# A change to a kernel

A Trainium2 kernel in raw Bass. Each change is traced through the code before it is run; then its result is given, and at the end why.

## The inputs

The reference program's inputs, by name, type and shape:

~~~text
L0_attn_x: float32 [4, 1024, 256]
L0_attn_Wq: float32 [256, 256]
L0_attn_bq: float32 [256]
L0_attn_Wk: float32 [256, 64]
L0_attn_bk: float32 [64]
L0_attn_Wv: float32 [256, 64]
L0_attn_bv: float32 [64]
L0_attn_Wc: float32 [64, 64]
L0_attn_We: float32 [64, 64]
L0_attn_Wo: float32 [256, 256]
L0_attn_bo: float32 [256]
L0_attn_gamma: float32 [256]
L0_attn_beta: float32 [256]
L0_ffn_W_r: float32 [256, 256]
L0_ffn_W_k: float32 [256, 256]
L0_ffn_W_v: float32 [256, 256]
L0_ffn_mu_r: float32 [256]
L0_ffn_mu_k: float32 [256]
~~~

## The kernel

This version passes the check below. Parts that the changes do not touch are left out, as marked.

~~~python
from contextlib import ExitStack
import concourse.bass as bass
from concourse import mybir
P = 128
ALU = mybir.AluOpType
ACT = mybir.ActivationFunctionType
F32 = mybir.dt.float32
F32R = mybir.dt.float32r
AX_X = mybir.AxisListType.X
LN_EPS = 1e-5
DEN_EPS = 1e-6
def build(nc, x, wq, bq, wk, bk, wv, bv, wc, we, wo, bo, gamma, beta, w_r, w_k, w_v, mu_r, mu_k, out):
    NB, S, D = x.shape
    NC = S // P
    KD = D // P
    G, HD = 4, 16
    KV = G * HD
    HALF = P // 2
    T = NB * P
    assert D == 256 and NB == 4 and KV == wk.shape[1] and NC % 2 == 0
    def chunk_at(dram, start):
        return dram.rearrange("b t d -> b (t d)")[:, bass.ds(start, P * D)].rearrange("b (t d) -> t b d", d=D)
    with ExitStack() as ctx:
        def sb(name, *shape):
            return ctx.enter_context(nc.sbuf_tensor(name, [P, *shape], F32))
        def sem(name):
            return ctx.enter_context(nc.semaphore(name))
        def bank(name):
            return ctx.enter_context(nc.psum_tensor(name, [P, 512], F32))
        ps_x = [bank("ps_x0"), bank("ps_x1")]
        ps_y = [bank("ps_y0"), bank("ps_y1")]
        ps_z = [bank("ps_z0"), bank("ps_z1")]
        ps_w = [bank("ps_w0"), bank("ps_w1")]
# ... lines 34 to 39 left out
        spread_r = ctx.enter_context(nc.sbuf_tensor("spread_r", [P, 2, P], F32R))
# ... lines 41 to 47 left out
        wo_sb = sb("wo_sb", 2, D)
        bq_col, neg_bq, bq_1 = sb("bq_col", 2), sb("neg_bq", 2), sb("bq_1", 2)
        gamma_bc, beta_bc, bo_bc = sb("gamma_bc", D), sb("beta_bc", D), sb("bo_bc", D)
        mu_r_col, mu_k_col = sb("mu_r_col", KD), sb("mu_k_col", KD)
# ... lines 52 to 69 left out
        denT, den, rden, rdenT, rden_bc = sb("denT", T), sb("den", NB, 16), sb("rden", NB, 16), ctx.enter_context(nc.sbuf_tensor("rdenT", [P, T], F32R)), sb("rden_bc", 2, T)
        rden_parts = sb("rden_parts", NB, 2, 16)
        dstate = sb("dstate", NB, 2, P)
        state = [sb(f"state{i}", NB, 2, P) for i in range(2)]
        probs = sb("probs", 2, 2, 512)
        oT = sb("oT", 2, NB, 2, HALF)
        y_tok, t_tok, x2_tok, z_tok = sb("y_tok", NB, D), sb("t_tok", NB, D), sb("x2_tok", NB, D), sb("z_tok", NB, D)
        stats1, mv1, rstd1 = sb("stats1", NB, 6), sb("mv1", NB, 2), sb("rstd1", NB)
        stats2, mv2, rstd2, nbias2 = sb("stats2", NB, 6), sb("mv2", NB, 2), sb("rstd2", NB), sb("nbias2", NB)
        zT = sb("zT", KD, NB, P + 1)
        dz, xr, xk = sb("dz", KD * NB, P), sb("xr", KD, NB, P), sb("xk", KD, NB, P)
        relu_k, k_act = sb("relu_k", 2, T), sb("k_act", 2, T)
        tanh_r, gated, out_tok = sb("tanh_r", 2, 512), sb("gated", 2, 512), sb("out_tok", NB, D)
        kv_in, q_in, ffn_w_in, rows_in = sem("kv_weights_in"), sem("q_weights_in"), sem("ffn_weights_in"), sem("rows_in")
        wq_ready, out_stored = sem("wq_ready"), sem("out_stored")
# ... lines 85 to 89 left out
        s_q_ps, s_nq, s_eq, s_qf = sem("q_ps"), sem("negq"), sem("expq"), sem("qf_ready")
# ... lines 91 to 96 left out
        s_rT_ps, s_rT, s_rb_ps, s_rb = sem("rdenT_ps"), sem("rdenT_ready"), sem("rdenbc_ps"), sem("rdenbc_ready")
        s_sc, s_pr, s_o, s_oT = sem("scores_ps"), sem("probs_ready"), sem("o_ps"), sem("oT_ready")
        s_y_ps, s_y, s_st1, s_rs1, s_t, s_x2 = (
            sem("y_ps"), sem("y_ready"), sem("stats1_done"), sem("rstd1_done"), sem("t_ready"), sem("x2_ready"))
        s_st2, s_rs2, s_nb, s_z = sem("stats2_done"), sem("rstd2_done"), sem("nbias2_ready"), sem("z_ready")
        s_zT_ps, s_zcar, s_zT, s_dz, s_xk, s_xr = (
            sem("zT_ps"), sem("zshift_ready"), sem("zT_ready"), sem("dz_ready"), sem("xk_ready"), sem("xr_ready"))
        s_k_ps, s_rl, s_ka, s_r_ps, s_th, s_v_ps, s_gt, s_out = (
            sem("k_ps"), sem("relu_ready"), sem("kact_ready"), sem("r_ps"), sem("tanh_ready"), sem("v_ps"),
            sem("gated_ready"), sem("out_ready"))
        first = lambda c: isinstance(c, int) and c == 0
        within = lambda c: not isinstance(c, int) or c < NC
        def steps(eng, step, mix_only):
            step(0, 0, False, False)
            step(1, 1, True, False)
            with eng.Fori(0, NC // 2 - 2) as pair:
                step(2 * pair + 2, 0, True, False)
                step(2 * pair + 3, 1, True, False)
            step(NC - 2, 0, True, False)
            step(NC - 1, 1, True, True)
            mix_only(NC - 1, 1)
        block = ctx.enter_context(nc.Block())
        kv_loads = [(wk_in[:], wk.rearrange("(k p) n -> p k n", p=P)), (wv_in[:], wv.rearrange("(k p) n -> p k n", p=P)),
                    (wc_in[0:64, :], wc), (we_in[0:64, :], we),
# ... lines 121 to 130 left out
        KV_IN, Q_IN, FFN_IN, ROWS_IN = (16 * len(part) for part in (kv_loads, q_loads, ffn_loads, row_loads))
        @block.sync
        def _(sp):
# ... lines 134 to 136 left out
            def load_ahead(c, p):
                sp.wait_ge(s_xb, c + 1)
                sp.wait_ge(s_a, 4 * c + 4)
                load(c + 2, p)
            def store(m):
                sp.wait_ge(s_out, 2 * m + 3)
                sp.dma_start(chunk_at(out, m * P * D), out_tok[:]).then_inc(out_stored, 16)
# ... lines 144 to 155 left out
                    load_ahead(2 * pair + i, p)
                    store(2 * pair + i - 1)
            load_ahead(NC - 3, 1)
            for m in range(NC - 4, NC):
                store(m)
            sp.wait_ge(out_stored, 16 * NC + 16)
        @block.gpsimd
        def _(pool):
            links = [0]
            def link(ins):
                links[0] += 1
                ins.then_inc(pool_link, 1)
                pool.wait_ge(pool_link, links[0])
            def rstd(dst, mv, eps, stats_done, stats_value, done, value):
                pool.wait_ge(stats_done, stats_value)
                nc.gpsimd.tensor_tensor(dst[:], mv[:, :, 1], eps[:], ALU.add).then_inc(done, 1)
                pool.wait_ge(done, value)
                nc.gpsimd.tensor_tensor(dst[:], dst[:], neg_half[:], ALU.pow).then_inc(done, 1)
            def norm_x(n):
                rstd(rstd0, mv0, ln_eps, s_st0, 8 * n + 8, s_rs0, 2 * n + 1)
            def add_beta(n, p):
                if not isinstance(n, int) or n >= 2:
                    pool.wait_ge(s_x2, 4 * n - 4)
                nc.gpsimd.tensor_tensor(xb_tok[p][:], x_in[p][:], beta_bc[:].unsqueeze(1).to_broadcast([P, NB, D]),
                                        ALU.add).then_inc(s_xb, 1)
            def add_bo(c, p):
                pool.wait_ge(s_a, 4 * c + 4)
                if not isinstance(c, int) or c >= 2:
                    pool.wait_ge(s_y, 2 * c - 2)
                nc.gpsimd.tensor_tensor(abo_tok[p][:], a_tok[:], bo_bc[:].unsqueeze(1).to_broadcast([P, NB, D]),
                                        ALU.add).then_inc(s_ab, 1)
            def mix_norms(m):
                rstd(rstd1, mv1, ln_eps, s_st1, 8 * m + 8, s_rs1, 2 * m + 1)
                rstd(rstd2, mv2, ln_eps, s_st2, 8 * m + 8, s_rs2, 2 * m + 1)
            def finish(m):
                pool.wait_ge(out_stored, 16 * m + 16)
                for i in range(2):
                    pool.wait_ge(s_gt, 2 * m + i + 2)
                    nc.gpsimd.tensor_tensor(out_tok[:, 2 * i:2 * i + 2, :],
                                            gated[:, i].rearrange("p (b d) -> p b d", b=2),
                                            x2_tok[:, 2 * i:2 * i + 2, :], ALU.add).then_inc(s_out, 1)
            def states(n, p):
                pool.wait_ge(s_dS, n + 1)
                if not first(n):
                    pool.wait_ge(s_next, n)
                nc.gpsimd.tensor_tensor(state[p][:, :, 1, :], state[p][:, :, 0, :], dstate[:, :, 0, :],
                                        ALU.add).then_inc(s_mid, 1)
                nc.gpsimd.tensor_tensor(state[1 - p][:, :, 0, :], state[p][:, :, 0, :], dstate[:, :, 1, :],
                                        ALU.add).then_inc(s_next, 1)
            def step(c, p, mix, last):
                if mix:
                    mix_norms(c - 1)
                if not last:
                    add_bo(c + 1, 1 - p)
                    add_beta(c + 1, 1 - p)
                    states(c + 1, 1 - p)
                if within(c + 2):
                    norm_x(c + 2)
                if mix:
                    finish(c - 1)
            def mix_only(m, p):
                mix_norms(m)
                finish(m)
            link(nc.gpsimd.memset(ident[:], 0.0))
            link(nc.gpsimd.affine_select(out=ident[:], in_=ident[:], compare_op=ALU.not_equal, fill=1.0, base=0,
                                         pattern=[[-1, P]], channel_multiplier=1))
# ... lines 222 to 257 left out
            add_bo(0, 0)
            add_beta(0, 0)
            states(0, 0)
            steps(pool, step, mix_only)
        @block.tensor
        def _(pe):
            mm, tr = nc.tensor.matmul, nc.tensor.transpose
            def transpose_a(n):
                pe.wait_ge(s_a, 4 * n + 4)
                if not first(n):
                    pe.wait_ge(s_ks, 4 * n)
                for k in range(KD):
                    for b in range(NB):
                        last = tr(ps_x[k][:, b * P:(b + 1) * P], a_tok[:, b, k * P:(k + 1) * P], ident[:])
                    last.then_inc(s_aT_ps, 1)
            def queries(n, a):
                if a == 0:
                    pe.wait_ge(s_aT, 2 * n + 2)
                for k in range(KD):
                    last = mm(ps_x[a][:, :], wq_sb[:, k, a, :], aT[:, k, :], start=(k == 0), stop=(k == KD - 1))
                last.then_inc(s_q_ps, 1)
            def keys_values(n, bank):
                for b in range(NB):
                    for k in range(KD):
                        last = mm(bank[:, b * P:(b + 1) * P], aT[:, k, b * P:(b + 1) * P], wkv_sb[:, k, :],
                                  start=(k == 0), stop=(k == KD - 1))
                last.then_inc(s_kv_ps, 1)
            def out_projection(m, i):
                if i == 0:
                    pe.wait_ge(s_oT, 2 * m + 2)
                pe.wait_ge(s_gt, 2 * m + 1)
                for b in (2 * i, 2 * i + 1):
                    for a in range(2):
                        last = mm(ps_w[i][:, (b % 2) * D:(b % 2 + 1) * D], oT[:, a, b, :, :], wo_sb[:, a, :],
                                  start=(a == 0), stop=(a == 1))
                last.then_inc(s_y_ps, 1)
            def key_sums(n):
                pe.wait_ge(s_kf, 2 * n + 2)
                if not first(n):
                    pe.wait_ge(s_rb, 2 * n)
                for b in range(NB):
                    last = tr(ps_x[0][:, b * P:(b + 1) * P], kf[:, b * G:(b + 1) * G, :, :], ident[:])
                last.then_inc(s_kT_ps, 1)
                for b in range(NB):
                    last = mm(ps_x[1][:, b * P:(b + 1) * P], kf[:, b * G:(b + 1) * G, :, :], tri[:], start=True, stop=True)
                last.then_inc(s_ks_ps, 1)
            def state_increments(n):
                pe.wait_ge(s_kf, 2 * n + 2)
                pe.wait_ge(s_kv, 5 * n + 5)
                if not first(n):
                    pe.wait_ge(s_pr, 8 * n)
                for b in range(NB):
                    last = mm(ps_z[1][:, b * P:(b + 1) * P], kf[:, b * G:(b + 1) * G, :, :], v_half[:, b, :, :],
                              start=True, stop=True)
                last.then_inc(s_dS_ps, 1)
# ... lines 313 to 351 left out
            def denominators(c):
                pe.wait_ge(s_prod, c + 1)
                if not first(c):
                    pe.wait_ge(s_y, 2 * c)
                for a in range(2):
                    last = mm(ps_w[0][32 * a:32 * a + 32, :], head_ones[:], prod[:, a, :], start=True, stop=True)
                last.then_inc(s_den_ps, 1)
            def denominators_by_token(c):
                pe.wait_ge(s_denT, c + 1)
                for b in range(NB):
                    last = tr(ps_w[1][:, b * P:(b + 1) * P], denT[:, b * P:(b + 1) * P], ident[:])
                last.then_inc(s_dtok_ps, 1)
            def reciprocals(c):
                pe.wait_ge(s_rden, c + 1)
                for b in range(NB):
                    last = tr(ps_w[0][0:32, b * P:(b + 1) * P], rden_parts[:, b, :, :], ident[:])
                last.then_inc(s_rT_ps, 1)
            def spread_reciprocals(c, last_chunk):
                if not last_chunk:
                    pe.wait_ge(s_kv, 5 * c + 7)
                pe.wait_ge(s_rT, c + 1)
                for a in range(2):
                    mm(ps_x[a][:, :], spread_r[0:32, a, :], rdenT[0:32, :], start=True, stop=True).then_inc(s_rb_ps, 1)
            def transpose_z(m, c):
                pe.wait_ge(s_z, 4 * m + 4)
                if c is not None:
                    pe.wait_ge(s_rT, c + 1)
                for k in range(KD):
                    for b in range(NB):
                        last = tr(ps_w[k][:, b * P:(b + 1) * P], z_tok[:, b, k * P:(k + 1) * P], ident[:])
                    last.then_inc(s_zT_ps, 1)
            def mix_k(m):
                pe.wait_ge(s_xk, 2 * m + 2)
                for n in range(2):
                    for k in range(KD):
                        last = mm(ps_w[n][:, :], wkT[:, k, n * P:(n + 1) * P], xk[:, k, :, :], start=(k == 0),
                                  stop=(k == KD - 1))
                    last.then_inc(s_k_ps, 1)
            def mix_r(m, c):
                pe.wait_ge(s_xr, 2 * m + 2)
                if c is None:
                    pe.wait_ge(s_rb, 2 * m + 2)
                    pe.wait_ge(s_th, 2 * m)
                elif c == NC - 1 if isinstance(c, int) else False:
                    pe.wait_ge(s_rb, 2 * c + 2)
# ... lines 397 to 404 left out
            def mix_v(m):
                pe.wait_ge(s_ka, 2 * m + 2)
                for b in range(NB):
                    for k in range(KD):
                        last = mm(ps_w[b // 2][:, (b % 2) * D:(b % 2 + 1) * D], k_act[:, k, b * P:(b + 1) * P],
                                  wvT[:, k, :], start=(k == 0), stop=(k == KD - 1))
                    if b % 2:
                        last.then_inc(s_v_ps, 1)
            def step(c, p, mix, last):
                scores(c, p, 0)
                if mix:
                    out_projection(c - 1, 0)
                if not last:
                    transpose_a(c + 1)
                scores(c, p, 1)
                if mix:
                    out_projection(c - 1, 1)
                outputs(c, p, 0)
                denominators(c)
                scores(c, p, 2)
                if not last:
                    queries(c + 1, 0)
                outputs(c, p, 1)
                if not last:
                    queries(c + 1, 1)
                denominators_by_token(c)
                scores(c, p, 3)
                outputs(c, p, 2)
                reciprocals(c)
                if not last:
                    pe.wait_ge(s_qf, 2 * c + 4)
                    keys_values(c + 1, ps_x[0])
                if mix:
                    transpose_z(c - 1, c)
                outputs(c, p, 3)
                spread_reciprocals(c, last)
                if not last:
                    state_increments(c + 1)
                    key_sums(c + 1)
                if mix:
                    mix_k(c - 1)
                    mix_r(c - 1, c)
                    mix_v(c - 1)
            def mix_only(m, p):
                out_projection(m, 0)
                out_projection(m, 1)
                transpose_z(m, None)
                mix_k(m)
                mix_r(m, None)
                mix_v(m)
            pe.wait_ge(pool_const, 1)
            pe.wait_ge(kv_in, KV_IN)
            tr(ps_z[0][0:64, 0:64], wc_in[0:64, :], ident[0:64, 0:64])
# ... lines 458 to 490 left out
            pe.wait_ge(prep_sb, 4)
            pe.wait_ge(rows_in, ROWS_IN)
            pe.wait_ge(dve_const, 2)
            steps(pe, step, mix_only)
        @block.scalar
        def _(act):
            def copy(dst, src, **kw):
                return nc.scalar.activation(dst, src, ACT.Copy, **kw)
            def a_out(n):
                for k in range(KD):
                    act.wait_ge(s_aT_ps, 2 * n + k + 1)
                    copy(aT[:, k, :], ps_x[k][:, :]).then_inc(s_aT, 1)
            def queries(n):
                for a in range(2):
                    act.wait_ge(s_q_ps, 2 * n + a + 1)
                    nc.scalar.activation(eq[:, a, :], ps_x[a][:, :], ACT.Relu, bias=neg_bq[:, a:a + 1],
                                         scale=-1.0).then_inc(s_nq, 1)
                for a in range(2):
                    act.wait_ge(s_nq, 2 * n + a + 1)
                    nc.scalar.activation(eq[:, a, :], eq[:, a, :], ACT.Exp, scale=-1.0).then_inc(s_eq, 1)
            def keys(n):
                act.wait_ge(s_kv, 5 * n + 1)
                nc.scalar.activation(ek[:], kb[:], ACT.Exp).then_inc(s_ek, 1)
            def key_sums(n):
                act.wait_ge(s_kT_ps, n + 1)
                for j in range(2):
                    copy(kfT[:, j, :], ps_x[0][:, :], scale=row_mask[:, j:j + 1]).then_inc(s_kT, 1)
                act.wait_ge(s_ks_ps, n + 1)
                if not first(n):
                    act.wait_ge(s_carry, n)
                for b in range(NB):
                    nc.scalar.activation(ksum[:, b * P:(b + 1) * P], ps_x[1][:, b * P:(b + 1) * P], ACT.Identity,
                                         bias=ksum_carry[:, b:b + 1]).then_inc(s_ks, 1)
                act.wait_ge(s_ks, 4 * n + 4)
                copy(ksum_carry[:], ksum[:].rearrange("p (b t) -> p b t", b=NB)[:, :, P - 1]).then_inc(s_carry, 1)
            def step(c, p, mix, last):
                if not last:
                    a_out(c + 1)
                act.wait_ge(s_den_ps, c + 1)
                copy(denT[0:64, :], ps_w[0][0:64, :]).then_inc(s_denT, 1)
                if not last:
                    queries(c + 1)
                if mix:
                    normalise_z(c - 1)
                act.wait_ge(s_rT_ps, c + 1)
                copy(rdenT[0:32, :], ps_w[0][0:32, :]).then_inc(s_rT, 1)
                if not last:
                    keys(c + 1)
                if mix:
                    shift_z(c - 1)
                for a in range(2):
                    act.wait_ge(s_rb_ps, 2 * c + a + 1)
                    copy(rden_bc[:, a, :], ps_x[a][:, :]).then_inc(s_rb, 1)
                if not last:
                    key_sums(c + 1)
                if mix:
                    channel(c - 1)
            def normalise_z(m):
                act.wait_ge(s_rs2, 2 * m + 2)
                act.wait_ge(s_nb, m + 1)
                for b in range(NB):
                    nc.scalar.activation(z_tok[:, b, :], x2_tok[:, b, :], ACT.Identity, bias=nbias2[:, b:b + 1],
                                         scale=rstd2[:, b:b + 1]).then_inc(s_z, 1)
            def shift_z(m):
                copy(zT[:, :, :, 0], zT[:, :, :, P]).then_inc(s_zcar, 1)
                act.wait_ge(s_zcar, m + 1)
                if not first(m):
                    act.wait_ge(s_xr, 2 * m)
                for k in range(KD):
                    act.wait_ge(s_zT_ps, 2 * m + k + 1)
                    copy(zT[:, k, :, 1:P + 1], ps_w[k][:, :].rearrange("p (b t) -> p b t", b=NB)).then_inc(s_zT, 1)
            def channel(m):
                for n in range(2):
                    act.wait_ge(s_k_ps, 2 * m + n + 1)
                    nc.scalar.activation(relu_k[:, n, :], ps_w[n][:, :], ACT.Relu).then_inc(s_rl, 1)
                for i in range(2):
                    act.wait_ge(s_r_ps, 2 * m + i + 1)
                    nc.scalar.activation(tanh_r[:, i, :], ps_x[i][:, :], ACT.Tanh, scale=0.5).then_inc(s_th, 1)
            def mix_only(m, p):
                normalise_z(m)
                shift_z(m)
                channel(m)
            with nc.allow_non_contiguous_dma(reason="bias and mixing vectors, one element a partition"):
                for dst, src in q_loads:
                    act.dma_start(dst, src).then_inc(q_in, 16)
# ... lines 576 to 595 left out
            copy(wvT[:].rearrange("p k n -> p (k n)"), ps_y[1][:, :], scale=0.5).then_inc(prep_sb, 1)
            act.wait_ge(pool_const, 2)
            key_sums(0)
            steps(act, step, mix_only)
        @block.vector
        def _(dve):
            V = nc.vector
# ... lines 603 to 605 left out
            def row_stats(src, stats, mv, done, c):
                for b in range(NB):
                    V.bn_stats(stats[:, b, :], src[:, b, :]).then_inc(done, 1)
                dve.wait_ge(done, 8 * c + NB)
                V.memset(wait_carrier[:], 0.0)
                for b in range(NB):
                    V.bn_aggr(mv[:, b, :], stats[:, b, :]).then_inc(done, 1)
            def norm_x(c, p):
                dve.wait_ge(x_loaded[p], 8 * c + (16 if p == 0 else 8))
                row_stats(x_in[p], stats0, mv0, s_st0, c)
            def norm_x_scale(c, p):
                dve.wait_ge(s_st0, 8 * c + 8)
                dve.wait_ge(s_rs0, 2 * c + 2)
                if not first(c):
                    dve.wait_ge(s_aT_ps, 2 * c)
                    dve.wait_ge(s_ab, c)
                for b in range(NB):
                    V.tensor_scalar(a_tok[:, b, :], x_in[p][:, b, :], mv0[:, b, 0:1], rstd0[:, b:b + 1], ALU.subtract,
                                    ALU.mult).then_inc(s_a, 1)
# ... lines 625 to 643 left out
            def queries(n, p):
                for a in range(2):
                    dve.wait_ge(s_eq, 2 * n + a + 1)
                    V.scalar_tensor_tensor(out=qf[p][:, a, :], in0=ps_x[a][:, :], scalar=bq_1[:, a:a + 1],
                                           in1=eq[:, a, :], op0=ALU.add, op1=ALU.max).then_inc(s_qf, 1)
            def add_residual(m, p, i):
                if i == 0:
                    dve.wait_ge(s_ab, m + 1)
                dve.wait_ge(s_y_ps, 2 * m + i + 1)
                V.tensor_tensor(y_tok[:, 2 * i:2 * i + 2, :], ps_w[i][:, :].rearrange("p (b d) -> p b d", b=2),
                                abo_tok[p][:, 2 * i:2 * i + 2, :], ALU.add).then_inc(s_y, 1)
                if i == 1:
                    dve.wait_ge(s_y, 2 * m + 2)
                    row_stats(y_tok, stats1, mv1, s_st1, m)
            def state_increment(c):
                dve.wait_ge(s_dS_ps, c + 1)
                if not first(c):
                    dve.wait_ge(s_next, c)
                V.tensor_tensor(dstate[:].rearrange("p b u (g j d) -> p (b u g) j d", g=G, j=2),
                                ps_z[1][:, :].rearrange("p (r d) -> p r d", d=HD).unsqueeze(2).to_broadcast([P, 32, 2, HD]),
                                head_rep[:].rearrange("p r (g j d) -> p (r g) j d", g=G, j=2),
                                ALU.mult).then_inc(s_dS, 1)
            def denominator_terms(c, p):
                dve.wait_ge(s_ks, 4 * c + 4)
                dve.wait_ge(s_qf, 2 * c + 2)
                V.tensor_tensor(prod[:], qf[p][:], ksum[:].unsqueeze(1).to_broadcast([P, 2, T]), ALU.mult).then_inc(s_prod, 1)
            def mask(c, b):
                if not (first(c) and b < 2):
                    dve.wait_ge(s_o, 4 * c + b - 1)
                for z in range(2):
                    dve.wait_ge(s_sc, 16 * c + 4 * b + z + 3)
                    V.tensor_tensor(probs[:, b % 2, z, :].rearrange("p (r s) -> p r s", s=HALF),
                                    ps_z[z][:, :].rearrange("p (r s) -> p r s", s=HALF),
                                    causal[:].unsqueeze(1).to_broadcast([P, 8, HALF]), ALU.mult).then_inc(s_pr, 1)
            def second_residual(m, p):
                dve.wait_ge(s_st1, 8 * m + 8)
                for b in range(NB):
                    V.scalar_tensor_tensor(out=t_tok[:, b, :], in0=y_tok[:, b, :], scalar=mv1[:, b, 0:1], in1=gamma_bc[:],
                                           op0=ALU.subtract, op1=ALU.mult).then_inc(s_t, 1)
                dve.wait_ge(s_rs1, 2 * m + 2)
                dve.wait_ge(s_xb, m + 1)
                dve.wait_ge(s_out, 2 * m + 1)
                for b in range(NB):
                    dve.wait_ge(s_t, 4 * m + b + 1)
                    V.scalar_tensor_tensor(out=x2_tok[:, b, :], in0=t_tok[:, b, :], scalar=rstd1[:, b:b + 1],
                                           in1=xb_tok[p][:, b, :], op0=ALU.mult, op1=ALU.add).then_inc(s_x2, 1)
            def second_stats(m):
                dve.wait_ge(s_x2, 4 * m + 4)
                row_stats(x2_tok, stats2, mv2, s_st2, m)
            def second_bias(m):
                dve.wait_ge(s_st2, 8 * m + 8)
                dve.wait_ge(s_rs2, 2 * m + 2)
                V.scalar_tensor_tensor(out=nbias2[:], in0=mv2[:, :, 0], scalar=-1.0, in1=rstd2[:], op0=ALU.mult,
                                       op1=ALU.mult).then_inc(s_nb, 1)
            def reciprocal(c):
                dve.wait_ge(s_dtok_ps, c + 1)
                V.tensor_scalar(den[:].rearrange("p b (a n) -> p b a n", a=2),
                                ps_w[1][:, :].rearrange("p (b a n) -> p b a n", b=NB, a=4)[:, :, 0:2, 0:8],
                                DEN_EPS, None, ALU.add).then_inc(s_den, 1)
                dve.wait_ge(s_den, c + 1)
                V.reciprocal(rden[:], den[:]).then_inc(s_rparts, 1)
                dve.wait_ge(s_rparts, 2 * c + 1)
                V.tensor_copy(rden_parts[:, :, 0, :].bitcast(F32R), rden[:]).then_inc(s_rparts, 1)
                dve.wait_ge(s_rparts, 2 * c + 2)
                V.tensor_tensor(rden_parts[:, :, 1, :], rden[:], rden_parts[:, :, 0, :], ALU.subtract).then_inc(s_rden, 1)
            def divide(c):
                dve.wait_ge(s_o, 4 * c + 4)
                dve.wait_ge(s_rb, 2 * c + 2)
                for u in range(2):
                    V.tensor_tensor(oT[:, :, :, u, :], ps_y[u][:, :].rearrange("p (b a s) -> p a b s", b=NB, a=2),
                                    rden_bc[:].rearrange("p a (b u s) -> p a b u s", b=NB, u=2)[:, :, :, u, :],
                                    ALU.mult).then_inc(s_oT, 1)
            def token_difference(m):
                dve.wait_ge(s_zT, 2 * m + 2)
                now, before = zT[:, :, :, 1:P + 1], zT[:, :, :, 0:P]
                V.tensor_tensor(dz[:], now.rearrange("p k b t -> p (k b) t"), before.rearrange("p k b t -> p (k b) t"),
                                ALU.subtract).then_inc(s_dz, 1)
            def token_shift(m):
                dve.wait_ge(s_dz, m + 1)
                for dst, mu, done in ((xk, mu_k_col, s_xk), (xr, mu_r_col, s_xr)):
                    for k in range(KD):
                        V.scalar_tensor_tensor(out=dst[:, k], in0=dz[:, k * NB:(k + 1) * NB, :], scalar=mu[:, k:k + 1],
                                               in1=zT[:, k, :, 0:P], op0=ALU.mult, op1=ALU.add).then_inc(done, 1)
            def square_k(m):
                for i in range(2):
                    dve.wait_ge(s_rl, 2 * m + i + 1)
                    V.tensor_tensor(k_act[:, i], relu_k[:, i], relu_k[:, i], ALU.mult).then_inc(s_ka, 1)
            def gate(m):
                for i in range(2):
                    dve.wait_ge(s_th, 2 * m + i + 1)
                    dve.wait_ge(s_v_ps, 2 * m + i + 1)
                    V.scalar_tensor_tensor(out=gated[:, i, :], in0=tanh_r[:, i, :], scalar=1.0, in1=ps_w[i][:, :],
                                           op0=ALU.add, op1=ALU.mult).then_inc(s_gt, 1)
            def step(c, p, mix, last):
                denominator_terms(c, p)
                mask(c, 0)
                if mix:
                    add_residual(c - 1, 1 - p, 0)
                mask(c, 1)
                if mix:
                    add_residual(c - 1, 1 - p, 1)
                if mix:
                    second_residual(c - 1, 1 - p)
                    second_stats(c - 1)
                mask(c, 2)
                if mix:
                    second_bias(c - 1)
                reciprocal(c)
                if not last:
                    queries(c + 1, 1 - p)
                mask(c, 3)
                if not last:
                    keys_values(c + 1, 1 - p, ps_x[0])
                if mix:
                    token_difference(c - 1)
                    token_shift(c - 1)
                divide(c)
                if not last:
                    state_increment(c + 1)
                if within(c + 2):
                    norm_x(c + 2, p)
                if mix:
                    square_k(c - 1)
                if within(c + 2):
                    norm_x_scale(c + 2, p)
                if mix:
                    gate(c - 1)
            def mix_only(m, p):
                add_residual(m, p, 0)
                add_residual(m, p, 1)
                second_residual(m, p)
                second_stats(m)
                second_bias(m)
                token_difference(m)
                token_shift(m)
                square_k(m)
                gate(m)
            norm_x(0, 0)
            dve.wait_ge(pool_const, 1)
            for j in range(2):
# ... lines 784 to 799 left out
            norm_x_scale(1, 1)
            dve.wait_ge(rows_in, ROWS_IN)
            state_increment(0)
            steps(dve, step, mix_only)
_INS = ['L0_attn_x', 'L0_attn_Wq', 'L0_attn_bq', 'L0_attn_Wk', 'L0_attn_bk', 'L0_attn_Wv', 'L0_attn_bv', 'L0_attn_Wc',
        'L0_attn_We', 'L0_attn_Wo', 'L0_attn_bo', 'L0_attn_gamma', 'L0_attn_beta', 'L0_ffn_W_r', 'L0_ffn_W_k',
        'L0_ffn_W_v', 'L0_ffn_mu_r', 'L0_ffn_mu_k']
def kernel(**inputs):
# ... lines 808 to 813 left out
    for name in _INS:
        a = _np.ascontiguousarray(inputs[name])
        arrays[f"in_{name}_dram"] = a
        args.append(nc.dram_tensor(f"in_{name}_dram", a.shape, _mybir.dt.from_np(a.dtype), kind="ExternalInput").ap())
    args.append(nc.dram_tensor("out_dram", inputs['L0_attn_x'].shape, _mybir.dt.float32, kind="ExternalOutput").ap())
# ... lines 819 to 822 left out
~~~

## The check

Each version is built for the chip and then run in the instruction-level simulator with its race detector on. The run must end, and the outputs must be finite and agree with the reference within bounds. A version can fail by a data race, a semaphore race, a deadlock, NaN or inf, wrong values, a read of memory that it has not written, or a refusal by the build. The simulator fills memory that was never written with NaN and refuses most reads of bytes that still belong to an earlier tile.

## Change 1, to the kernel above

~~~diff
--- before.py
+++ after.py
@@ -73,7 +73,8 @@
         state = [sb(f"state{i}", NB, 2, P) for i in range(2)]
         probs = sb("probs", 2, 2, 512)
         oT = sb("oT", 2, NB, 2, HALF)
-        y_tok, t_tok, x2_tok, z_tok = sb("y_tok", NB, D), sb("t_tok", NB, D), sb("x2_tok", NB, D), sb("z_tok", NB, D)
+        y_tok, t_tok, z_tok = sb("y_tok", NB, D), sb("t_tok", NB, D), sb("z_tok", NB, D)
+        x2_tok = [sb(f"x2_tok{i}", NB, D) for i in range(2)]
         stats1, mv1, rstd1 = sb("stats1", NB, 6), sb("mv1", NB, 2), sb("rstd1", NB)
         stats2, mv2, rstd2, nbias2 = sb("stats2", NB, 6), sb("mv2", NB, 2), sb("rstd2", NB), sb("nbias2", NB)
         zT = sb("zT", KD, NB, P + 1)
@@ -106,15 +107,14 @@
             sem("gated_ready"), sem("out_ready"))
         first = lambda c: isinstance(c, int) and c == 0
         within = lambda c: not isinstance(c, int) or c < NC
-        def steps(eng, step, mix_only):
-            step(0, 0, False, False)
-            step(1, 1, True, False)
+        def steps(eng, step, finale):
+            step(0, 0, False)
+            step(1, 1, True)
             with eng.Fori(0, NC // 2 - 2) as pair:
-                step(2 * pair + 2, 0, True, False)
-                step(2 * pair + 3, 1, True, False)
-            step(NC - 2, 0, True, False)
-            step(NC - 1, 1, True, True)
-            mix_only(NC - 1, 1)
+                step(2 * pair + 2, 0, True)
+                step(2 * pair + 3, 1, True)
+            step(NC - 2, 0, True)
+            finale(NC - 1, 1)
         block = ctx.enter_context(nc.Block())
         kv_loads = [(wk_in[:], wk.rearrange("(k p) n -> p k n", p=P)), (wv_in[:], wv.rearrange("(k p) n -> p k n", p=P)),
                     (wc_in[0:64, :], wc), (we_in[0:64, :], we),
@@ -156,9 +156,13 @@
                     load_ahead(2 * pair + i, p)
                     store(2 * pair + i - 1)
             load_ahead(NC - 3, 1)
-            for m in range(NC - 4, NC):
+            for m in range(NC - 4, NC - 1):
                 store(m)
-            sp.wait_ge(out_stored, 16 * NC + 16)
+            for i in range(2):
+                sp.wait_ge(s_out, 2 * NC + i)
+                sp.dma_start(chunk_at(out, (NC - 1) * P * D)[:, 2 * i:2 * i + 2, :],
+                             out_tok[:, 2 * i:2 * i + 2, :]).then_inc(out_stored, 16)
+            sp.wait_ge(out_stored, 16 * NC + 32)
         @block.gpsimd
         def _(pool):
             links = [0]
@@ -187,13 +191,13 @@
             def mix_norms(m):
                 rstd(rstd1, mv1, ln_eps, s_st1, 8 * m + 8, s_rs1, 2 * m + 1)
                 rstd(rstd2, mv2, ln_eps, s_st2, 8 * m + 8, s_rs2, 2 * m + 1)
-            def finish(m):
+            def finish(m, p):
                 pool.wait_ge(out_stored, 16 * m + 16)
                 for i in range(2):
                     pool.wait_ge(s_gt, 2 * m + i + 2)
                     nc.gpsimd.tensor_tensor(out_tok[:, 2 * i:2 * i + 2, :],
                                             gated[:, i].rearrange("p (b d) -> p b d", b=2),
-                                            x2_tok[:, 2 * i:2 * i + 2, :], ALU.add).then_inc(s_out, 1)
+                                            x2_tok[p][:, 2 * i:2 * i + 2, :], ALU.add).then_inc(s_out, 1)
             def states(n, p):
                 pool.wait_ge(s_dS, n + 1)
                 if not first(n):
@@ -202,20 +206,21 @@
                                         ALU.add).then_inc(s_mid, 1)
                 nc.gpsimd.tensor_tensor(state[1 - p][:, :, 0, :], state[p][:, :, 0, :], dstate[:, :, 1, :],
                                         ALU.add).then_inc(s_next, 1)
-            def step(c, p, mix, last):
+            def step(c, p, mix):
                 if mix:
                     mix_norms(c - 1)
-                if not last:
-                    add_bo(c + 1, 1 - p)
-                    add_beta(c + 1, 1 - p)
-                    states(c + 1, 1 - p)
+                add_bo(c + 1, 1 - p)
+                add_beta(c + 1, 1 - p)
+                states(c + 1, 1 - p)
                 if within(c + 2):
                     norm_x(c + 2)
                 if mix:
-                    finish(c - 1)
-            def mix_only(m, p):
-                mix_norms(m)
-                finish(m)
+                    finish(c - 1, 1 - p)
+            def finale(c, p):
+                mix_norms(c - 1)
+                mix_norms(c)
+                finish(c - 1, 1 - p)
+                finish(c, p)
             link(nc.gpsimd.memset(ident[:], 0.0))
             link(nc.gpsimd.affine_select(out=ident[:], in_=ident[:], compare_op=ALU.not_equal, fill=1.0, base=0,
                                          pattern=[[-1, P]], channel_multiplier=1))
@@ -258,7 +263,7 @@
             add_bo(0, 0)
             add_beta(0, 0)
             states(0, 0)
-            steps(pool, step, mix_only)
+            steps(pool, step, finale)
         @block.tensor
         def _(pe):
             mm, tr = nc.tensor.matmul, nc.tensor.transpose
@@ -282,13 +287,14 @@
                         last = mm(bank[:, b * P:(b + 1) * P], aT[:, k, b * P:(b + 1) * P], wkv_sb[:, k, :],
                                   start=(k == 0), stop=(k == KD - 1))
                 last.then_inc(s_kv_ps, 1)
-            def out_projection(m, i):
+            def out_projection(m, i, banks):
                 if i == 0:
                     pe.wait_ge(s_oT, 2 * m + 2)
-                pe.wait_ge(s_gt, 2 * m + 1)
+                if banks is ps_w:
+                    pe.wait_ge(s_gt, 2 * m + 1)
                 for b in (2 * i, 2 * i + 1):
                     for a in range(2):
-                        last = mm(ps_w[i][:, (b % 2) * D:(b % 2 + 1) * D], oT[:, a, b, :, :], wo_sb[:, a, :],
+                        last = mm(banks[i][:, (b % 2) * D:(b % 2 + 1) * D], oT[:, a, b, :, :], wo_sb[:, a, :],
                                   start=(a == 0), stop=(a == 1))
                 last.then_inc(s_y_ps, 1)
             def key_sums(n):
@@ -366,15 +372,17 @@
                 for b in range(NB):
                     last = tr(ps_w[0][0:32, b * P:(b + 1) * P], rden_parts[:, b, :, :], ident[:])
                 last.then_inc(s_rT_ps, 1)
-            def spread_reciprocals(c, last_chunk):
-                if not last_chunk:
+            def spread_reciprocals(c):
+                if c != NC - 1 if isinstance(c, int) else True:
                     pe.wait_ge(s_kv, 5 * c + 7)
                 pe.wait_ge(s_rT, c + 1)
                 for a in range(2):
                     mm(ps_x[a][:, :], spread_r[0:32, a, :], rdenT[0:32, :], start=True, stop=True).then_inc(s_rb_ps, 1)
             def transpose_z(m, c):
                 pe.wait_ge(s_z, 4 * m + 4)
-                if c is not None:
+                if c is None:
+                    pe.wait_ge(s_gt, 2 * m + 1)
+                else:
                     pe.wait_ge(s_rT, c + 1)
                 for k in range(KD):
                     for b in range(NB):
@@ -390,7 +398,6 @@
             def mix_r(m, c):
                 pe.wait_ge(s_xr, 2 * m + 2)
                 if c is None:
-                    pe.wait_ge(s_rb, 2 * m + 2)
                     pe.wait_ge(s_th, 2 * m)
                 elif c == NC - 1 if isinstance(c, int) else False:
                     pe.wait_ge(s_rb, 2 * c + 2)
@@ -410,48 +417,62 @@
                                   wvT[:, k, :], start=(k == 0), stop=(k == KD - 1))
                     if b % 2:
                         last.then_inc(s_v_ps, 1)
-            def step(c, p, mix, last):
+            def step(c, p, mix):
                 scores(c, p, 0)
                 if mix:
-                    out_projection(c - 1, 0)
-                if not last:
-                    transpose_a(c + 1)
+                    out_projection(c - 1, 0, ps_w)
+                transpose_a(c + 1)
                 scores(c, p, 1)
                 if mix:
-                    out_projection(c - 1, 1)
+                    out_projection(c - 1, 1, ps_w)
                 outputs(c, p, 0)
                 denominators(c)
                 scores(c, p, 2)
-                if not last:
-                    queries(c + 1, 0)
+                queries(c + 1, 0)
                 outputs(c, p, 1)
-                if not last:
-                    queries(c + 1, 1)
+                queries(c + 1, 1)
                 denominators_by_token(c)
                 scores(c, p, 3)
                 outputs(c, p, 2)
                 reciprocals(c)
-                if not last:
-                    pe.wait_ge(s_qf, 2 * c + 4)
-                    keys_values(c + 1, ps_x[0])
+                pe.wait_ge(s_qf, 2 * c + 4)
+                keys_values(c + 1, ps_x[0])
                 if mix:
                     transpose_z(c - 1, c)
                 outputs(c, p, 3)
-                spread_reciprocals(c, last)
-                if not last:
-                    state_increments(c + 1)
-                    key_sums(c + 1)
+                spread_reciprocals(c)
+                state_increments(c + 1)
+                key_sums(c + 1)
                 if mix:
                     mix_k(c - 1)
                     mix_r(c - 1, c)
                     mix_v(c - 1)
-            def mix_only(m, p):
-                out_projection(m, 0)
-                out_projection(m, 1)
-                transpose_z(m, None)
-                mix_k(m)
-                mix_r(m, None)
-                mix_v(m)
+            def finale(c, p):
+                scores(c, p, 0)
+                out_projection(c - 1, 0, ps_w)
+                scores(c, p, 1)
+                out_projection(c - 1, 1, ps_w)
+                outputs(c, p, 0)
+                denominators(c)
+                scores(c, p, 2)
+                outputs(c, p, 1)
+                denominators_by_token(c)
+                scores(c, p, 3)
+                outputs(c, p, 2)
+                reciprocals(c)
+                transpose_z(c - 1, c)
+                outputs(c, p, 3)
+                spread_reciprocals(c)
+                mix_k(c - 1)
+                pe.wait_ge(s_pr, 8 * c + 8)
+                out_projection(c, 0, ps_z)
+                out_projection(c, 1, ps_z)
+                mix_r(c - 1, c)
+                mix_v(c - 1)
+                transpose_z(c, None)
+                mix_k(c)
+                mix_r(c, None)
+                mix_v(c)
             pe.wait_ge(pool_const, 1)
             pe.wait_ge(kv_in, KV_IN)
             tr(ps_z[0][0:64, 0:64], wc_in[0:64, :], ident[0:64, 0:64])
@@ -491,7 +512,7 @@
             pe.wait_ge(prep_sb, 4)
             pe.wait_ge(rows_in, ROWS_IN)
             pe.wait_ge(dve_const, 2)
-            steps(pe, step, mix_only)
+            steps(pe, step, finale)
         @block.scalar
         def _(act):
             def copy(dst, src, **kw):
@@ -523,33 +544,45 @@
                                          bias=ksum_carry[:, b:b + 1]).then_inc(s_ks, 1)
                 act.wait_ge(s_ks, 4 * n + 4)
                 copy(ksum_carry[:], ksum[:].rearrange("p (b t) -> p b t", b=NB)[:, :, P - 1]).then_inc(s_carry, 1)
-            def step(c, p, mix, last):
-                if not last:
-                    a_out(c + 1)
+            def denominators(c):
                 act.wait_ge(s_den_ps, c + 1)
                 copy(denT[0:64, :], ps_w[0][0:64, :]).then_inc(s_denT, 1)
-                if not last:
-                    queries(c + 1)
-                if mix:
-                    normalise_z(c - 1)
+            def reciprocals(c):
                 act.wait_ge(s_rT_ps, c + 1)
                 copy(rdenT[0:32, :], ps_w[0][0:32, :]).then_inc(s_rT, 1)
-                if not last:
-                    keys(c + 1)
-                if mix:
-                    shift_z(c - 1)
+            def spread_reciprocals(c):
                 for a in range(2):
                     act.wait_ge(s_rb_ps, 2 * c + a + 1)
                     copy(rden_bc[:, a, :], ps_x[a][:, :]).then_inc(s_rb, 1)
-                if not last:
-                    key_sums(c + 1)
+            def step(c, p, mix):
+                a_out(c + 1)
+                denominators(c)
+                queries(c + 1)
+                if mix:
+                    normalise_z(c - 1, 1 - p)
+                reciprocals(c)
+                keys(c + 1)
+                if mix:
+                    shift_z(c - 1)
+                spread_reciprocals(c)
+                key_sums(c + 1)
                 if mix:
                     channel(c - 1)
-            def normalise_z(m):
+            def finale(c, p):
+                denominators(c)
+                normalise_z(c - 1, 1 - p)
+                reciprocals(c)
+                shift_z(c - 1)
+                spread_reciprocals(c)
+                channel(c - 1)
+                normalise_z(c, p)
+                shift_z(c)
+                channel(c)
+            def normalise_z(m, p):
                 act.wait_ge(s_rs2, 2 * m + 2)
                 act.wait_ge(s_nb, m + 1)
                 for b in range(NB):
-                    nc.scalar.activation(z_tok[:, b, :], x2_tok[:, b, :], ACT.Identity, bias=nbias2[:, b:b + 1],
+                    nc.scalar.activation(z_tok[:, b, :], x2_tok[p][:, b, :], ACT.Identity, bias=nbias2[:, b:b + 1],
                                          scale=rstd2[:, b:b + 1]).then_inc(s_z, 1)
             def shift_z(m):
                 copy(zT[:, :, :, 0], zT[:, :, :, P]).then_inc(s_zcar, 1)
@@ -566,10 +599,6 @@
                 for i in range(2):
                     act.wait_ge(s_r_ps, 2 * m + i + 1)
                     nc.scalar.activation(tanh_r[:, i, :], ps_x[i][:, :], ACT.Tanh, scale=0.5).then_inc(s_th, 1)
-            def mix_only(m, p):
-                normalise_z(m)
-                shift_z(m)
-                channel(m)
             with nc.allow_non_contiguous_dma(reason="bias and mixing vectors, one element a partition"):
                 for dst, src in q_loads:
                     act.dma_start(dst, src).then_inc(q_in, 16)
@@ -596,7 +625,7 @@
             copy(wvT[:].rearrange("p k n -> p (k n)"), ps_y[1][:, :], scale=0.5).then_inc(prep_sb, 1)
             act.wait_ge(pool_const, 2)
             key_sums(0)
-            steps(act, step, mix_only)
+            steps(act, step, finale)
         @block.vector
         def _(dve):
             V = nc.vector
@@ -646,11 +675,11 @@
                     dve.wait_ge(s_eq, 2 * n + a + 1)
                     V.scalar_tensor_tensor(out=qf[p][:, a, :], in0=ps_x[a][:, :], scalar=bq_1[:, a:a + 1],
                                            in1=eq[:, a, :], op0=ALU.add, op1=ALU.max).then_inc(s_qf, 1)
-            def add_residual(m, p, i):
+            def add_residual(m, p, i, banks):
                 if i == 0:
                     dve.wait_ge(s_ab, m + 1)
                 dve.wait_ge(s_y_ps, 2 * m + i + 1)
-                V.tensor_tensor(y_tok[:, 2 * i:2 * i + 2, :], ps_w[i][:, :].rearrange("p (b d) -> p b d", b=2),
+                V.tensor_tensor(y_tok[:, 2 * i:2 * i + 2, :], banks[i][:, :].rearrange("p (b d) -> p b d", b=2),
                                 abo_tok[p][:, 2 * i:2 * i + 2, :], ALU.add).then_inc(s_y, 1)
                 if i == 1:
                     dve.wait_ge(s_y, 2 * m + 2)
@@ -682,14 +711,15 @@
                                            op0=ALU.subtract, op1=ALU.mult).then_inc(s_t, 1)
                 dve.wait_ge(s_rs1, 2 * m + 2)
                 dve.wait_ge(s_xb, m + 1)
-                dve.wait_ge(s_out, 2 * m + 1)
+                if not first(m):
+                    dve.wait_ge(s_out, 2 * m - 1)
                 for b in range(NB):
                     dve.wait_ge(s_t, 4 * m + b + 1)
-                    V.scalar_tensor_tensor(out=x2_tok[:, b, :], in0=t_tok[:, b, :], scalar=rstd1[:, b:b + 1],
+                    V.scalar_tensor_tensor(out=x2_tok[p][:, b, :], in0=t_tok[:, b, :], scalar=rstd1[:, b:b + 1],
                                            in1=xb_tok[p][:, b, :], op0=ALU.mult, op1=ALU.add).then_inc(s_x2, 1)
-            def second_stats(m):
+            def second_stats(m, p):
                 dve.wait_ge(s_x2, 4 * m + 4)
-                row_stats(x2_tok, stats2, mv2, s_st2, m)
+                row_stats(x2_tok[p], stats2, mv2, s_st2, m)
             def second_bias(m):
                 dve.wait_ge(s_st2, 8 * m + 8)
                 dve.wait_ge(s_rs2, 2 * m + 2)
@@ -718,48 +748,46 @@
                 now, before = zT[:, :, :, 1:P + 1], zT[:, :, :, 0:P]
                 V.tensor_tensor(dz[:], now.rearrange("p k b t -> p (k b) t"), before.rearrange("p k b t -> p (k b) t"),
                                 ALU.subtract).then_inc(s_dz, 1)
-            def token_shift(m):
+            def token_shift(m, dst, mu, done):
                 dve.wait_ge(s_dz, m + 1)
-                for dst, mu, done in ((xk, mu_k_col, s_xk), (xr, mu_r_col, s_xr)):
-                    for k in range(KD):
-                        V.scalar_tensor_tensor(out=dst[:, k], in0=dz[:, k * NB:(k + 1) * NB, :], scalar=mu[:, k:k + 1],
-                                               in1=zT[:, k, :, 0:P], op0=ALU.mult, op1=ALU.add).then_inc(done, 1)
+                for k in range(KD):
+                    V.scalar_tensor_tensor(out=dst[:, k], in0=dz[:, k * NB:(k + 1) * NB, :], scalar=mu[:, k:k + 1],
+                                           in1=zT[:, k, :, 0:P], op0=ALU.mult, op1=ALU.add).then_inc(done, 1)
+            for_k, for_r = (xk, mu_k_col, s_xk), (xr, mu_r_col, s_xr)
             def square_k(m):
                 for i in range(2):
                     dve.wait_ge(s_rl, 2 * m + i + 1)
                     V.tensor_tensor(k_act[:, i], relu_k[:, i], relu_k[:, i], ALU.mult).then_inc(s_ka, 1)
             def gate(m):
+                dve.wait_ge(s_out, 2 * m + 1)
                 for i in range(2):
                     dve.wait_ge(s_th, 2 * m + i + 1)
                     dve.wait_ge(s_v_ps, 2 * m + i + 1)
                     V.scalar_tensor_tensor(out=gated[:, i, :], in0=tanh_r[:, i, :], scalar=1.0, in1=ps_w[i][:, :],
                                            op0=ALU.add, op1=ALU.mult).then_inc(s_gt, 1)
-            def step(c, p, mix, last):
+            def step(c, p, mix):
                 denominator_terms(c, p)
                 mask(c, 0)
                 if mix:
-                    add_residual(c - 1, 1 - p, 0)
+                    add_residual(c - 1, 1 - p, 0, ps_w)
                 mask(c, 1)
                 if mix:
-                    add_residual(c - 1, 1 - p, 1)
-                if mix:
+                    add_residual(c - 1, 1 - p, 1, ps_w)
                     second_residual(c - 1, 1 - p)
-                    second_stats(c - 1)
+                    second_stats(c - 1, 1 - p)
                 mask(c, 2)
                 if mix:
                     second_bias(c - 1)
                 reciprocal(c)
-                if not last:
-                    queries(c + 1, 1 - p)
+                queries(c + 1, 1 - p)
                 mask(c, 3)
-                if not last:
-                    keys_values(c + 1, 1 - p, ps_x[0])
+                keys_values(c + 1, 1 - p, ps_x[0])
                 if mix:
                     token_difference(c - 1)
-                    token_shift(c - 1)
+                    token_shift(c - 1, *for_k)
+                    token_shift(c - 1, *for_r)
                 divide(c)
-                if not last:
-                    state_increment(c + 1)
+                state_increment(c + 1)
                 if within(c + 2):
                     norm_x(c + 2, p)
                 if mix:
@@ -768,16 +796,34 @@
                     norm_x_scale(c + 2, p)
                 if mix:
                     gate(c - 1)
-            def mix_only(m, p):
-                add_residual(m, p, 0)
-                add_residual(m, p, 1)
-                second_residual(m, p)
-                second_stats(m)
-                second_bias(m)
-                token_difference(m)
-                token_shift(m)
-                square_k(m)
-                gate(m)
+            def finale(c, p):
+                denominator_terms(c, p)
+                mask(c, 0)
+                add_residual(c - 1, 1 - p, 0, ps_w)
+                mask(c, 1)
+                add_residual(c - 1, 1 - p, 1, ps_w)
+                second_residual(c - 1, 1 - p)
+                mask(c, 2)
+                second_stats(c - 1, 1 - p)
+                reciprocal(c)
+                mask(c, 3)
+                second_bias(c - 1)
+                token_difference(c - 1)
+                token_shift(c - 1, *for_k)
+                divide(c)
+                token_shift(c - 1, *for_r)
+                square_k(c - 1)
+                add_residual(c, p, 0, ps_z)
+                add_residual(c, p, 1, ps_z)
+                second_residual(c, p)
+                second_stats(c, p)
+                gate(c - 1)
+                second_bias(c)
+                token_difference(c)
+                token_shift(c, *for_k)
+                token_shift(c, *for_r)
+                square_k(c)
+                gate(c)
             norm_x(0, 0)
             dve.wait_ge(pool_const, 1)
             for j in range(2):
@@ -800,7 +846,7 @@
             norm_x_scale(1, 1)
             dve.wait_ge(rows_in, ROWS_IN)
             state_increment(0)
-            steps(dve, step, mix_only)
+            steps(dve, step, finale)
 _INS = ['L0_attn_x', 'L0_attn_Wq', 'L0_attn_bq', 'L0_attn_Wk', 'L0_attn_bk', 'L0_attn_Wv', 'L0_attn_bv', 'L0_attn_Wc',
         'L0_attn_We', 'L0_attn_Wo', 'L0_attn_bo', 'L0_attn_gamma', 'L0_attn_beta', 'L0_ffn_W_r', 'L0_ffn_W_k',
         'L0_ffn_W_v', 'L0_ffn_mu_r', 'L0_ffn_mu_k']
~~~

### Trace

1. The hunks in order.
- `x2_tok` becomes two SBUF buffers; growth is NB*D*4 = 4096 bytes a partition.
- `steps` drops `last` and replaces the last step plus `mix_only` with `finale(NC - 1, 1)`.
- SP: the last chunk is stored in halves, waiting `s_out` at 2*NC + i; the final wait is 16*NC + 32.
- Pool: `finish(m, p)`; `finale` runs both `mix_norms`, then both `finish`.
- PE: `out_projection` takes `banks`; the `s_gt` wait applies only for `ps_w`. `spread_reciprocals` tests c. `transpose_z(m, None)` gains an `s_gt` wait, `mix_r(m, None)` loses an `s_rb` wait. `finale` interleaves chunks c-1 and c, the latter's projection in `ps_z`.
- ACT: the parts of `step` are named, `normalise_z` takes p, `finale` is added.
- DVE: `banks` and p are passed; the `s_out` wait of `second_residual` moves to 2*m - 1 and `gate` gains 2*m + 1; `token_shift` is split; `finale` is added.

2. Space and names. Only 4096 bytes are added, and the full total cannot be formed because allocations are left out. The visible buffers come to roughly 95 KiB of about 208 KiB usable. Every printed use of `x2_tok` now has an index. `for_k` and `for_r` are bound before any call.

3. Parity. `step(1, 1, True)` handles chunk 0 with `1 - p` = 0 in `second_residual`, `second_stats`, `normalise_z` and `finish`. A middle trip, step(2, 0), handles chunk 1 with index 1. For NC-1, `finale` uses p = 1 for c and 0 for c-1. All four users agree.

4. Is the looser `s_out` wait enough for `x2_tok[p]`? `store(m)` waits 2*m + 3 after `finish(m)`, so the count starts at 1 from an increment in left-out lines. Chunk m overwrites chunk m-2, whose `finish` gives 2*(m-2) + 3 = 2*m - 1, exactly the wait. The ACT reader `normalise_z(m-2)` precedes tanh(m-2), then gate(m-2), then finish(m-2). For m = 0 there is no earlier reader; for m = 1 the value 1 suffices and buffer 1 is fresh; for m = 2 the wait is 3, after `finish(0)`.

5. What else did the old 2*m + 1 wait protect? `gated` is overwritten by gate(m) and read by finish(m-1). The new `dve.wait_ge(s_out, 2 * m + 1)` in `gate` covers it. Pool's read of `mv2` is covered by `s_rs2`; `t_tok` by the `s_x2` wait in `second_stats`.

6. The DVE finale against the Pool finale: can `mix_norms(c)` ahead of `finish(c - 1)` form a cycle? `mix_norms(c)` needs `s_st1` and `s_st2` at 8c+8. DVE produces these in `add_residual(c, p, 1, ps_z)` and `second_stats(c, p)`. Between them `second_residual(c)` needs `s_rs1` 2c+2, from the first half of `mix_norms(c)`, and `s_out` 2c-1, from `finish(c-2)` in the previous step. Then `gate(c - 1)` needs only 2c-1 and releases `finish(c - 1)`, reaching 2c+1, which `gate(c)` needs. No cycle.

7. Are the small statistics overwritten early? Pool rewrites `rstd2` for c after `s_st2` 8c+8. DVE issues that work after `square_k(c - 1)`, which waited on `s_rl` from `channel(c - 1)`, later than `normalise_z(c - 1)` on ACT; the Trainium skill describes that queue as strict FIFO. The `z_tok` transpose and `s_zT` waited by `token_difference(c - 1)` close the same chain by data. `nbias2` and `mv2` follow the same chain. `rstd1` is read by the x2 operations of c-1, whose `s_x2` was waited in `second_stats(c - 1)`.

8. PSUM bank `ps_z`. Scores are read there by `mask`, with `s_pr` rising 8 a chunk. Before the projection PE has `pe.wait_ge(s_pr, 8 * c + 8)`, so all eight mask reads are complete. `state_increment(c)` read `ps_z[1]` earlier on DVE. After that nothing else printed writes `ps_z`; `scores` is unseen, but it is last called before this point. DVE reads bank i only after `s_y_ps` reaches 2c+i+1. The DVE read of bank 0 during PE's write of bank 1 touches another bank, so there is no collision of the kind the Trainium skill's PSUM page describes.

9. PSUM bank `ps_w`. In `finale`, `denominators(c)` waits `s_y` 2c, both reads of c-1. `transpose_z(c - 1, c)` waits `s_rT` c+1; that follows `s_rden`, so the DVE read of `ps_w[1]` is done. `mix_k(c - 1)` follows `s_xk`, itself after `s_zT`. `mix_v` follows `s_ka`, after both relu reads. `transpose_z(c, None)` waits `s_gt` 2c+1. `finish(m)` waits 2m+i+2, so gate(c-1) leaves 2(c-1)+3 = 2c+1: both gate reads are finished.

10. Bank `ps_x` and the removed `s_rb` wait. `mix_r(c - 1, c)` with c = NC-1 already waits `s_rb` 2c+2 earlier on PE, the same value that was removed. `mix_r(c, None)` waits `s_th` 2c, the tanh reads of c-1. The rest of `mix_r` is left out. The conditional in `spread_reciprocals` parses as `(c != NC - 1) if isinstance(c, int) else True`, so it skips 5c+7 only in the finale, as `last_chunk` did.

11. Deadlock among PE, ACT and DVE in the finale. ACT `reciprocals(c)` now sits behind `normalise_z(c - 1)`, which waits `s_nb`, issued by DVE after `mask(c, 3)`. Does mask 3 need something behind ACT's block? It needs scores 3 and `s_o` 4c+2. PE reaches scores 3 after `denominators_by_token(c)`, whose `s_denT` ACT gives first. PE `reciprocals(c)` needs `s_rden`, before mask 3 on DVE. Then `s_z`, `s_rT`, transposes, `s_zT`, `s_xk` follow in order. `divide(c)` needs `s_rb`, which ACT gives after `shift_z(c - 1)`; PE issues `spread_reciprocals` without needing DVE's later work. `out_projection(c)` needs `s_oT`, before `square_k(c - 1)`; `mix_v(c - 1)` then gets `s_ka`. It drains.

12. `shift_z(c)` begins with a copy into column 0 of `zT` before its `s_xr` wait. Could `token_shift(c - 1, *for_r)`, now delayed past `divide(c)`, still be reading column 0? ACT first passes `normalise_z(c)`, which waits `s_nb` c+1. DVE issues `second_bias(c)` after that shift and after `gate(c - 1)`, whose `s_th` depends on mix_r(c-1), hence on `s_xr` 2c. The read is finished.

13. Other reused buffers for c: `xk` is free after `s_rl`, `xr` after `s_th`, `k_act` after `s_v_ps`, `relu_k` and `tanh_r` after the DVE readers that precede `token_shift(c)`. `y_tok` readers of c-1 are covered by `s_t`. `oT` readers of c-1 are covered by `s_y_ps`.

14. Final stores. The passing total is 16*NC + 16: one initial 16 plus NC stores. Now it is 16 + 16(NC-1) + 32 = 16*NC + 32, matching. `finish(NC-1)` waits 16*NC, all stores to NC-2, and neither half store can start before `s_out` 2*NC, which follows that wait. So no other increment can meet it. Half 0 uses rows 0:2 while Pool writes 2:4. The slice on axis b matches `out_tok` in shape.

15. No fault was found. The riskiest new access is PE's write of the last projection into `ps_z`, closed by `pe.wait_ge(s_pr, 8 * c + 8)`; next is `x2_tok` reuse, closed by the 2*m - 1 wait. Remaining doubt lies in left-out allocations and the unseen bodies. The forecast is a pass.

Verdict before the run: it passes the check (chance of passing: 90 in 100).

### Result

The version passed the check.

## Why change 1 passed

A near version failed with a data race:

~~~text
RaceCondition: Single-core race (core 0)
WRITE(gated) without proper synchronization with prior op READ(gated) which is Pool instruction #120, but this WRITE is only synchronized with Pool instructions through #119.
Prior Instruction I-433 :  PL TensorTensor wait:S[gated_ready]>=14 out=[dt.float32@out_tok_set:[[1024, 128], [1, 512]]] in=[dt.float32@gated_set:[[1024, 128], [1, 512]], dt.float32@x2_tok0_set:[[1024, 128], [1, 512]]] op=AluOpType.add  update:S[out_ready]++1
[cut]
~~~

From that version to this one:

~~~diff
--- before.py
+++ after.py
@@ -760,4 +760,5 @@
                     V.tensor_tensor(k_act[:, i], relu_k[:, i], relu_k[:, i], ALU.mult).then_inc(s_ka, 1)
             def gate(m):
+                dve.wait_ge(s_out, 2 * m + 1)
                 for i in range(2):
                     dve.wait_ge(s_th, 2 * m + i + 1)
~~~

The place that could most easily have broken is the reuse of `gated`. The passing kernel's `second_residual` waited `dve.wait_ge(s_out, 2 * m + 1)`, so `finish(m - 1)` had read `gated` before `gate(m)` wrote it. The change relaxes that wait to `2 * m - 1`, which covers only `finish(m - 2)`. In ordinary steps Pool runs `finish` of one chunk before `mix_norms` of the next, so the `s_rs2` wait in `second_bias` also covers the read. The Pool `finale` puts `mix_norms(c)` before `finish(c - 1, 1 - p)`, and that cover ends.

The near version differs only by lacking `dve.wait_ge(s_out, 2 * m + 1)` in `gate`. Its message names a Pool read waiting `S[gated_ready]>=14` with `x2_tok0`. By `2 * m + i + 2` this is `finish(6)`, i = 0. The write is likely `gate(7)`. Being ordered only through #119 fits `mix_norms(7)` ending just before that read. With the line, `gate(7)` waits for 15, which both halves of `finish(6)` must reach. The rule, from the message, is that a write needs a wait covering the earlier read on another engine.

On a chip. No chip run of this version is shown, and a pass in the simulator leaves that open.

The trace in hindsight. The forecast was right. Step 5 decided it: `gated` is overwritten by gate(m), read by finish(m-1), and closed by the wait in `gate`; step 6 showed that this wait makes no cycle. The start count of `s_out` in step 4 is inferred from `store`, its increment being left out. Steps 8 and 10 lean on the unseen `scores` and the partly unseen `mix_r`, and step 11 also on `outputs`; step 2 lacks a full space total. The pass settles those doubts for the checker only. Step 15 ranked the `ps_z` write and `x2_tok` reuse above `gated`, the reuse that the near run shows breaking without its line.

To carry over. When a second buffer lets a wait be relaxed, list every single buffer that the old wait also protected. Check each under the new order on the other engine, because a wait on later work there stops covering a read once that work is moved ahead of the read.
